# A change to a kernel

A Trainium2 kernel in raw Bass. Each change is traced through the code before it is run; then its result is given, and at the end why.

## The inputs

From the reference program:

~~~python
kernel_name = 'mk_gnn_resnorm_d2_gnn_r32_1cd0ec'
~~~

The reference program's inputs, by name, type and shape:

~~~text
x: float32 [3125, 128]
src: int32 [100000]
dst: int32 [100000]
edge_weight: float32 [100000]
L0_gnn_Ws: float32 [2, 128, 128]
L0_gnn_bs: float32 [2, 128]
L0_gnn_Wn: float32 [2, 128, 128]
L0_gnn_bn: float32 [2, 128]
L0_gnn_Wa: float32 [2, 256]
L0_gnn_ba: float32 [2]
L0_gnn_gamma: float32 [2, 128]
L0_gnn_beta: float32 [2, 128]
L1_gnn_kernel: float32 [128, 128]
L1_gnn_bias: float32 [128]
~~~

## The kernel

This version passes the check below. Parts that the changes do not touch are left out, as marked.

~~~python
from contextlib import ExitStack
import concourse.bass as bass
from concourse import mybir
ALU = mybir.AluOpType
ACT = mybir.ActivationFunctionType
AX = mybir.AxisListType
F32 = mybir.dt.float32
F16 = mybir.dt.float16
BF16 = mybir.dt.bfloat16
I32 = mybir.dt.int32
U8 = mybir.dt.uint8
EPS_NORM = 1e-5
EPS_SCORE = 1e-6
ROUND = float(3 << 22)
def gnn_kernel(nc, x, src, dst, edge_weight, Ws, bs, Wn, bn, Wa, ba, gamma, beta, kernel1, bias1, out, all_edges=None):
    N, D = x.shape
    E = src.shape[0]
    L = Ws.shape[0]
    P = 125
    T = N // P
    K = E // P
    assert N == P * T and E == P * K and D == 128
    PASSES = L + 1
    all_edges = E if all_edges is None else all_edges
    PER_BANK = 4
    BANKFULS = -(-T // PER_BANK)
    NW = D + 2
    ONE, B = D, D + 1
    WIN = 2
    GW = 25
    GP = 26
    KEYS = WIN * T
    COLS = -(-N // (WIN * P))
    GROUPS = -(-N // (WIN * GW))
    SLOTS = 128
    HV = 128
    BLOCK = 32
    NBLK = E // BLOCK
    LASTB = (E - SLOTS) // BLOCK
    SPLIT = [(0, 10), (10, 20), (20, 25)]
    CW = COLS * P * WIN
    GC = GW * WIN
    JT = 5
    JC = JT * P
    READY = [-(-(j + 1) * JC // GC) for j in range(T // JT)]
    with ExitStack() as ctx:
        def sb(name, shape, dt=F32):
            return ctx.enter_context(nc.sbuf_tensor(name, shape, dt))
        def sem(name):
            return ctx.enter_context(nc.semaphore(name))
        ps = ctx.enter_context(nc.psum_tensor("ps", [128, 8, 512], F32))
# ... lines 52 to 55 left out
        ab = sb("ab", [P, T * D])
        edgesT = sb("edgesT", [128, 5, COLS * 5 * GP], BF16)
        hot = sb("hot", [128, 2, HV + KEYS, GP], BF16)
        iota_rep = sb("iota_rep", [128, HV, GP], BF16)
        arena = sb("arena", [128, 20352])
        wideN = sb("wideN", [D, L, NW])
# ... lines 62 to 87 left out
        NB = nb[0:P, 0:T * NW].rearrange("p (t d) -> p t d", d=NW)
        accT = xa[:, 0:N]
        KW = nb[:, 0:3 * KEYS * GP].bitcast(BF16).rearrange("q (s k j w) -> q s k j w", s=2, j=3, w=GP)
        tmp = ab[:].rearrange("p (t d) -> p t d", d=D)
        HI = hot[:, :, 0:HV, :]
        KEY = hot[:, :, HV:HV + KEYS, :]
# ... lines 94 to 96 left out
        S = [score_bufs[:, j * JC:(j + 1) * JC] for j in range(2)]
        PR = [score_bufs[:, 2 * JC:3 * JC], nb[0:P, T * NW:T * NW + JC]]
        flat = arena[:]
        class Carve:
            def __init__(self):
                self.at = 0
            def __call__(self, parts, n):
                self.at += n
                assert self.at <= 20352
                return flat[0:parts, self.at - n:self.at]
# ... lines 107 to 111 left out
        C = flat[0:P, 0:-(-T * CW // 4)].bitcast(U8)[:, 0:T * CW].rearrange("p (r c) -> p r c", r=T)
        cut = Carve()
        W = [cut(P, T * 2 * P).rearrange("p (r c) -> p r c", r=T) for _ in range(2)]
        WT = [cut(P, T * P).rearrange("p (r q) -> p r q", r=T) for _ in range(2)]
# ... lines 116 to 139 left out
        COUNT_SPLIT = [(i * COLS * P // 4, (i + 1) * COLS * P // 4) for i in range(4)]
# ... lines 141 to 147 left out
        node_table = nc.dram_tensor("node_table", [N, NW], F32).ap()
        h_table = nc.dram_tensor("h_table", [N, D], F32).ap()
        a_table = nc.dram_tensor("a_table", [N, 1], F32).ap()
        x1_table = nc.dram_tensor("x1_table", [N, D], F32).ap()
        blocks = nc.dram_tensor("edge_blocks", [LASTB + 1, 3 * SLOTS], I32).ap()
# ... lines 153 to 227 left out
        LOADS = 16 * (9 * L + 2)
        NJ = T // JT
        USES = [range(l * NJ, (l + 1) * NJ + (NJ if l == L - 1 else 0)) for l in range(L)]
# ... lines 231 to 233 left out
        def is_fast(eng):
            eng.wait_ge(flag_ok, 1)
            return eng.value_load(fast_i[0:1, 0:1], min_val=0, max_val=1)
        RUN = 8
        MIX = {"vector": [0, 1, None, None], "tensor": [0, 1, 2, None, None], "scalar": [None, None, 0, 1, 2]}
        LEAD = 1
        assert GROUPS + LEAD <= 5 * COLS
        def steps_loop(eng, step, hook, mix=None, group=None, lead=0):
            for j in range(T // JT):
                G = READY[j] + lead
# ... lines 244 to 269 left out
                hook(j, 4)
        def whole(group, mix, G, slot):
            for part in mix:
                if part is not None:
                    group(G, slot, part)
        def first_groups(eng, group, mix, lead=0):
            first = READY[0] + lead
            with eng.Fori(0, first // 2) as i:
                whole(group, mix, i * 2, 0)
                whole(group, mix, i * 2 + 1, 1)
            for G in range(first // 2 * 2, first):
                whole(group, mix, G, G % 2)
        LAST = COLS - 1
        LAST_G = GROUPS - 5 * LAST
        def columns_loop(eng, body):
            body(0, 0, 5, 0)
            body(1, 1, 5, 1)
            with eng.Fori(0, (LAST - 2) // 2) as i:
                body(i * 2 + 2, 0, 5, 2)
                body(i * 2 + 3, 1, 5, 2)
            for s in range(2 + 2 * ((LAST - 2) // 2), LAST):
                body(s, s % 2, 5, 2)
            body(LAST, LAST % 2, LAST_G, 2)
        def behind_items(ks):
            items = []
            for q in range(BANKFULS):
                items += [("turn", q, k) for k in range(ks)]
                if q:
                    items.append(("product", q - 1, ks))
            return items + [("product", BANKFULS - 1, ks)]
        def column_items(ng, behind):
            builds = [("build", g, i) for g in range(ng) for i in range(3)]
            if not behind:
                return builds
            work, items, n = behind_items(2), [], 0
            for m, b in enumerate(builds):
                items.append(b)
                upto = (m + 1) * len(work) // len(builds)
                items += work[n:upto]
                n = upto
            return items
        def products_in(ng, g):
            at, found = -1, []
            for kind, a, b in column_items(ng, 1):
                if kind == "build":
                    at = a
                elif kind == "product" and at == g:
                    found.append(a)
            return found
        def span(q):
            return range(q * PER_BANK, min(T, (q + 1) * PER_BANK))
        FREE_A, FREE_AEV = 4, 3
        FREE_B = 2
        FREE_C, FREE_CEV, FREE_T, FREE_TEV, FREE_O, FREE_ADD = 4, 3, 14, 2, 7, 7
        NBU = -(-T // 3)
        U_ALL = NBU + 2 * BANKFULS
# ... lines 326 to 359 left out
                sp.wait_ge(fin_ok, q + 1)
                sp.dma_start(out.rearrange(hl, t=T)[:, t.start:t.stop, :], so[:, t.start:t.stop, :]).then_inc(out_ok, 16)
            sp.wait_ge(out_ok, 16 * BANKFULS)
            sp.wait_ge(blocks_out, 48)
        def use_of(l, j, second):
            return USES[l][2 * j + second] if l == L - 1 else USES[l][j]
        def of_group(a, j):
            return a[:, j * JT:(j + 1) * JT, :]
        def along_group(a, l):
            return a[:, l, :].unsqueeze(1).to_broadcast([P, JT, D])
        def inverse_deviation(pool, m):
            pool.wait_ge(stats_ok, m + 1)
            nc.gpsimd.tensor_tensor(rstd[:, m % 2, :], veps[:, m % 2, :], minus_half[:], ALU.pow).then_inc(rstd_ok, 1)
            pool.wait_ge(rstd_ok, m + 1)
        def pool_finish(pool, l):
            def link(ins):
                ins.then_inc(pchain, 1)
                p_steps[0] += 1
                pool.wait_ge(pchain, p_steps[0])
            def normalised(j, m):
                y, b = of_group(xs, j), m % 2
                inverse_deviation(pool, m)
                link(nc.gpsimd.tensor_tensor(y, y, mv[:, b, :, 0].unsqueeze(2).to_broadcast([P, JT, D]), ALU.subtract))
                return nc.gpsimd.tensor_tensor(y, y, rstd[:, b, :].unsqueeze(2).to_broadcast([P, JT, D]), ALU.mult)
            def outer(j):
                normalised(j, use_of(l, j, 1)).then_inc(new_x, 1)
            for j in range(NJ - 1):
                y, u = of_group(xs, j), of_group(accum, j)
                pool.wait_ge(mean_ok, l * (NJ - 1) + j + 1)
                nc.gpsimd.tensor_tensor(u, u, of_group(so, j), ALU.add).then_inc(pre_gelu, 1)
                if l == L - 1 and j:
                    outer(j - 1)
                pool.wait_ge(gelu_ok, l * NJ + j + 1)
                nc.gpsimd.tensor_tensor(y, y, u, ALU.add).then_inc(res_ok, 1)
                link(normalised(j, use_of(l, j, 0)))
                link(nc.gpsimd.tensor_tensor(y, y, along_group(gam, l), ALU.mult))
                last = nc.gpsimd.tensor_tensor(y, y, along_group(bet, l), ALU.add)
                if l < L - 1:
                    last.then_inc(new_x, 1)
                else:
                    link(last)
                    pool.wait_ge(x0_in, 16)
                    nc.gpsimd.tensor_tensor(y, y, of_group(x_in, j), ALU.add).then_inc(res_ok, 1)
            if l == L - 1:
                outer(NJ - 2)
            inverse_deviation(pool, use_of(l, NJ - 1, 0))
            if l == L - 1:
                inverse_deviation(pool, use_of(l, NJ - 1, 1))
        @block.gpsimd
        def _(pool):
            nc.gpsimd.iota(wins, pattern=[[1, COLS * P]], base=0, channel_multiplier=0, allow_small_or_imprecise_dtypes=True).then_inc(wins_ok, 1)
            nc.gpsimd.iota(small_i[:], pattern=[[1, D]], base=0, channel_multiplier=0).then_inc(iotas, 1)
            nc.gpsimd.iota(part_i[:], pattern=[[0, 1]], base=0, channel_multiplier=1).then_inc(iotas, 1)
            nc.gpsimd.iota(win_i[:], pattern=[[WIN * P, COLS]], base=0, channel_multiplier=WIN).then_inc(iotas, 1)
            nc.gpsimd.memset(edgesT[:].rearrange("q a w -> q (a w)").bitcast(I32), 0).then_inc(reps, 1)
            nc.gpsimd.iota(iota_rep[:], pattern=[[1, HV], [0, GP]], base=0, channel_multiplier=0, allow_small_or_imprecise_dtypes=True).then_inc(reps, 1)
            pool.wait_ge(blocks_out, 48)
            pool.wait_ge(bidx_ok, 1)
            for c in range(COLS):
                pool.indirect_dma_start(fetched[:, c].rearrange("p f e -> p (f e)"), None, blocks,
                                        bass.IndirectOffsetOnAxis(bidx[:, c:c + 1], 0)).then_inc(fetch_in, 16)
            nc.gpsimd.memset(minus_half[:], -0.5).then_inc(half_ok, 1)
            pool.wait_ge(half_ok, 1)
            fast = is_fast(pool)
            for l in range(PASSES):
                with pool.If(fast == 0):
                    pool.wait_ge(tab, 32 * (l + 1) if l < L else 32 * L + 16)
                    with pool.Fori(0, K) as k:
                        pool.wait_ge(g_idx[l], k * 2 + 2)
                        pool.wait_ge(g_msg[l], k + 1)
                        pool.sem_inc(g_go[l], 1)
                        if l < L:
                            pool.indirect_dma_start(rows, None, node_table, bass.IndirectOffsetOnAxis(gidx, 0)).then_inc(g_rows[l], 16)
                            pool.indirect_dma_start(a_dst, None, a_table, bass.IndirectOffsetOnAxis(aidx, 0)).then_inc(g_rows[l], 16)
                        else:
                            pool.indirect_dma_start(rows[:, 0:D], None, h_table, bass.IndirectOffsetOnAxis(gidx, 0)).then_inc(g_rows[l], 16)
                    for m in USES[l]:
                        inverse_deviation(pool, m)
                with pool.If(fast == 1):
                    if l < L:
                        pool_finish(pool, l)
                    else:
                        for m in USES[l]:
                            inverse_deviation(pool, m)
        def nb_row(r, c0, c1):
            if isinstance(r, int):
                return NB[:, r, c0:c1]
            return nb[0:P, 0:T * NW].rearrange("p (t d) -> p t d", d=NW)[:, bass.ds(r, 1), c0:c1].rearrange("p o d -> p (o d)")
        def count_group_on(pe):
            def group(G, slot, i):
                w0, w1 = SPLIT[i]
                pe.wait_ge(A_hot, G + 1)
                pe.wait_ge(A_ev, G * 3 + (i + 1))
                for w in range(w0, w1):
                    last = pe.matmul(ps[:, 4 + i, (w - w0) * KEYS:(w - w0 + 1) * KEYS], HI[:, slot, :, w],
                                     KEY[:, slot, :, w], start=True, stop=True)
                last.then_inc(A_bank, 1)
            return group
        def attention_products(pe, l, group):
            pe.sem_inc(B_mm[l], FREE_B)
            def hook(j, h):
                if h == 0 and j >= 2:
                    pe.wait_ge(B_ev[l], j - 1)
            def step(n, j, r, slot, first):
                pe.wait_ge(B_p[l], n + 1 + FREE_B)
                for k in range(JT):
                    last = pe.matmul(ps[0:P, 2 * (j % 2) + k // 3, (k % 3) * (D + 1):(k % 3 + 1) * (D + 1)],
                                     PR[slot][:, k * P:(k + 1) * P], nb_row(r, 0, D + 1),
                                     start=(first and k % 3 == 0), stop=False, skip_group_check=True)
                last.then_inc(B_mm[l], 1)
            steps_loop(pe, step, hook, MIX["tensor"], group, LEAD)
        def last_products(pe):
            pe.sem_inc(C_bank, FREE_C)
            pe.sem_inc(C_t, FREE_T)
            pe.sem_inc(C_o, FREE_O)
            def build(G, slot, i):
                w0, w1 = SPLIT[i]
                pe.wait_ge(C_hot, G + 1)
                pe.wait_ge(C_ev, G * 3 + (i + 1))
                for w in range(w0, w1):
                    for j in range(3):
                        last = pe.matmul(ps[:, i, (w - w0) * KEYS:(w - w0 + 1) * KEYS], HI[:, slot, :, w],
                                         KW[:, slot, :, j, w], start=(j == 0), stop=(j == 2))
                last.then_inc(C_bank, 1)
            def turn(par, q, k, evacs, n, bank):
                pe.wait_ge(C_ev, evacs)
                pe.wait_ge(C_tev, n + 1)
                for r in span(q):
                    last = pe.transpose(ps[0:P, bank, (r % PER_BANK) * P:(r % PER_BANK + 1) * P],
                                        W[par][:, r, k * P:(k + 1) * P], ident[0:P, 0:P])
                last.then_inc(C_t, 1)
            def product(sp, par, q, ks, turned):
                pe.wait_ge(C_tev, turned)
                if q == 0:
                    pe.wait_ge(C_h, sp + 1)
                pe.wait_ge(C_add, sp * 7 + (FREE_ADD + (q - 2 if q >= 3 else (0, -2, -1)[q])))
                n = len(span(q)) * P
                for k in range(ks):
                    last = pe.matmul(ps[:, 5 + q % 3, 0:n], hcur[:, par, k, :],
                                     WT[k][:, q * PER_BANK:q * PER_BANK + len(span(q)), :].rearrange("p r c -> p (r c)"),
                                     start=(k == 0), stop=(k == ks - 1))
                last.then_inc(C_o, 1)
            def column(s, par, ng, behind):
                for kind, a, b in column_items(ng, behind):
                    if kind == "build":
                        build(s * 5 + a, (par + a) % 2, b)
                    elif kind == "turn":
                        turn(1 - par, a, b, s * 15 + FREE_CEV, (s - 1) * 14 + (2 * a + b), 3 + b)
                    else:
                        product(s - 1, 1 - par, a, 2, (s - 1) * 14 + (2 * a + 2 + FREE_TEV))
            columns_loop(pe, column)
            for kind, a, b in behind_items(1):
                if kind == "turn":
                    turn(LAST % 2, a, b, LAST * 15 + 3 * LAST_G + FREE_CEV, LAST * 14 + a, 3 + a % 2)
                else:
                    product(LAST, LAST % 2, a, 1, LAST * 14 + a + 1 + FREE_TEV)
            pe.wait_ge(C_add, 7 * (LAST + 1) + FREE_ADD)
            for q in range(BANKFULS):
                for r in span(q):
                    last = pe.transpose(ps[0:P, q, (r % PER_BANK) * D:(r % PER_BANK + 1) * D], accT[:, r * P:(r + 1) * P], ident[:])
                last.then_inc(C_back, 1)
        def general_products(pe, l):
            def chunk(k, first):
                pe.wait_ge(g_oh[l], k + 1)
                pe.wait_ge(g_msg[l], k + 2)
                for t in range(T):
                    last = pe.matmul(ps[0:P, t // PER_BANK, (t % PER_BANK) * D:(t % PER_BANK + 1) * D], onehot[:, t, :], msg,
                                     start=(first and t % PER_BANK == 0), stop=False, skip_group_check=True)
                if l < L:
                    last = pe.matmul(ps[0:P, 7, 0:T], oh_row, oh_s, start=first, stop=False, skip_group_check=True)
                last.then_inc(g_used[l], 1)
            pe.sem_inc(g_used[l], 1)
            chunk(0, True)
            with pe.Fori(1, K) as k:
                chunk(k, False)
        @block.tensor
        def _(pe):
            count_group = count_group_on(pe)
            pe.wait_ge(consts, 1)
            for b in range(T):
                pe.wait_ge(cmp_ok, b + 1)
                for i, (w0, w1) in enumerate(COUNT_SPLIT):
                    last = pe.matmul(ps[0:1, 4 + i, 0:w1 - w0], ones16[:], cmp_[:, b, w0:w1], start=(b == 0), stop=(b == T - 1))
            last.then_inc(row_ps, 1)
            def nodes(l):
                pe.wait_ge(x_in_s, 16)
                pe.wait_ge(consts, 2)
                if l:
                    pe.wait_ge(B_ev[l - 1], NJ)
                for q in range(BANKFULS):
                    if l == 0 and q == 4:
                        pe.wait_ge(row_sb, 2)
                        for c in range(COLS):
                            last = pe.matmul(ps[0:P, 7, c:c + 1], count_row[:, c * P:(c + 1) * P], ones[0:1, 0:1],
                                             start=True, stop=True)
                        last.then_inc(cnt_ok, 1)
                    if l:
                        pe.wait_ge(new_x, (l - 1) * NJ + span(q)[-1] // JT + 1)
                    for t in span(q):
                        last = pe.transpose(ps[:, q, (t % PER_BANK) * P:(t % PER_BANK + 1) * P], xs[:, t, :], ident[0:P, 0:P])
                    last.then_inc(xt_ps, 1)
                pe.wait_ge(xt_sv, 4 * (l + 1))
                pe.wait_ge(xt_sa, 3 * (l + 1))
                pe.wait_ge(w_in, LOADS)
                if l == L:
                    for q in range(BANKFULS):
                        for t in span(q):
                            last = pe.matmul(ps[0:P, q, (t % PER_BANK) * D:(t % PER_BANK + 1) * D],
                                             xT[:, t * P:(t + 1) * P], kern[:], start=True, stop=True)
                        last.then_inc(nb_ps, 1)
                    return
                pe.wait_ge(wide_ok, L)
                for u in range(U_ALL):
                    if u >= 7:
                        pe.wait_ge(nb_sb, (NBU + BANKFULS) * l + u - 6)
                    if u < NBU:
                        for r in range(3 * u, min(T, 3 * u + 3)):
                            last = pe.matmul(ps[0:P, u % 7, (r % 3) * NW:(r % 3 + 1) * NW], xT[:, r::T], wideN[:, l, :], start=True, stop=True)
                        last.then_inc(nb_ps, 1)
                    elif u < NBU + BANKFULS:
                        for t in span(u - NBU):
                            last = pe.matmul(ps[0:P, u % 7, (t % PER_BANK) * D:(t % PER_BANK + 1) * D], xT[:, t * P:(t + 1) * P],
                                             wideS[:, l, :], start=True, stop=True)
                        last.then_inc(nb_ps, 1)
                    else:
                        q = u - NBU - BANKFULS
                        n = len(span(q)) * P
                        pe.matmul(ps[0:P, u % 7, 0:n], wa1_rep[:, l, :], xT[:, q * PER_BANK * P:q * PER_BANK * P + n],
                                  start=True, stop=True).then_inc(a_ps, 1)
            nodes(0)
            pe.wait_ge(nb_sb, NBU + BANKFULS)
            pe.wait_ge(a_sb, BANKFULS)
            for u in range(10):
                a, half = u // 2, u % 2
                pe.wait_ge(prep_ok, a + 1)
                if u >= 7:
                    pe.wait_ge(et_sb, u - 6)
                cs = range(8) if half == 0 else range(8, COLS)
                for j, c in enumerate(cs):
                    last = pe.transpose(ps[:, u % 7, :].bitcast(BF16)[:, j * 128:j * 128 + P], e_16[a][:, c, :], ident16[0:P, 0:P])
                last.then_inc(et_ps, 1)
            pe.wait_ge(caught_ok, 1)
            pe.wait_ge(bidx_ok, 1)
# ... lines 603 to 622 left out
        def gelu(act, l, j):
            act.wait_ge(pre_gelu, l * NJ + j + 1)
            u = accum[:, j * JT:(j + 1) * JT, :]
            nc.scalar.activation(u, u, ACT.Gelu).then_inc(gelu_ok, 1)
        def count_copies_on(act):
            def group(G, slot, i):
                w0, w1 = SPLIT[i]
                act.wait_ge(A_bank, G * 3 + (i + 1 + FREE_A))
                n = (w1 - w0) * WIN
                nc.scalar.copy(C[:, :, bass.ds(G * GC + WIN * w0, n)] if not isinstance(G, int) else
                               C[:, :, G * GC + WIN * w0:G * GC + WIN * w0 + n],
                               ps[0:P, 4 + i, 0:n * T].rearrange("p (c r) -> p r c", r=T)).then_inc(A_ev, 1)
            return group
        def attention_scores(act, l, group):
            def hook(j, h):
                if h == 2 and j:
                    gelu(act, l, j - 1)
            def step(n, j, r, slot, first):
                act.wait_ge(B_p[l], n + 1)
                nc.scalar.activation(S[slot], ab[:, j * JC:(j + 1) * JC], ACT.Sigmoid, bias=nb_row(r, B, B + 1)).then_inc(B_s[l], 1)
            act.wait_ge(nb_sb, (NBU + BANKFULS) * (l + 1))
            act.wait_ge(a_sb, BANKFULS * (l + 1))
            steps_loop(act, step, hook, MIX["scalar"], group)
            gelu(act, l, NJ - 1)
# ... lines 647 to 651 left out
            def build(G, g, par, i):
                w0, w1 = SPLIT[i]
                act.wait_ge(C_bank, G * 3 + (i + 1 + FREE_C))
                n = (w1 - w0) * WIN
                c0 = g * GC + WIN * w0
                nc.scalar.copy(W[par][:, :, c0:c0 + n], ps[0:P, i, 0:n * T].rearrange("p (c r) -> p r c", r=T)).then_inc(C_ev, 1)
            def turn(sp, q, k, n, bank):
                act.wait_ge(C_t, n + (1 + FREE_T))
                act.wait_ge(C_o, sp * 7 + (q + 1))
                m = len(span(q))
                nc.scalar.copy(WT[k][:, q * PER_BANK:q * PER_BANK + m, :],
                               ps[0:P, bank, 0:m * P].rearrange("p (r c) -> p r c", c=P)).then_inc(C_tev, 1)
            def rows_of_h(s, par, ks, behind):
                if behind:
                    act.wait_ge(C_o, s * 7)
                h = so[:, bass.ds(s * 2, ks), :] if not isinstance(s, int) else so[:, 2 * s:2 * s + ks, :]
                nc.scalar.copy(hcur[:, par, 0:ks, :], h).then_inc(C_h, 1)
            def column(s, par, ng, behind):
                rows_of_h(s, par, 2 if ng == 5 else 1, behind)
                if behind:
                    act.wait_ge(C_t, s * 14)
                for kind, a, b in column_items(ng, behind):
                    if kind == "build":
                        build(s * 5 + a, a, par, b)
                    elif kind == "turn":
                        turn(s - 1, a, b, (s - 1) * 14 + (2 * a + b), 3 + b)
# ... lines 678 to 681 left out
        def _(act):
# ... lines 683 to 686 left out
                act.dma_start(wa1[:, l:l + 1], Wa[l, 0:D].unsqueeze(1)).then_inc(w_in, 16)
                act.dma_start(wa2[:, l, :], Wa[l, D:2 * D].partition_broadcast(D)).then_inc(w_in, 16)
                act.dma_start(biasN[:, l, 0:D], bn[l].partition_broadcast(P)).then_inc(w_in, 16)
                act.dma_start(biasS[:, l, :], bs[l].partition_broadcast(P)).then_inc(w_in, 16)
                act.dma_start(ba_b[:, l:l + 1], ba[l:l + 1].partition_broadcast(P)).then_inc(w_in, 16)
                act.dma_start(gam[:, l, :], gamma[l].partition_broadcast(P)).then_inc(w_in, 16)
                act.dma_start(bet[:, l, :], beta[l].partition_broadcast(P)).then_inc(w_in, 16)
            act.dma_start(kern[:], kernel1).then_inc(w_in, 16)
            act.dma_start(bi1[:], bias1.partition_broadcast(P)).then_inc(w_in, 16)
            def nodes(l):
                for q in range(1, BANKFULS, 2):
                    n = len(span(q)) * P
                    act.wait_ge(xt_ps, l * BANKFULS + q + 1)
                    nc.scalar.copy(xT[:, q * PER_BANK * P:q * PER_BANK * P + n], ps[:, q, 0:n]).then_inc(xt_sa, 1)
                if l == L:
                    for q in range(BANKFULS):
                        t = span(q)
                        act.wait_ge(nb_ps, (NBU + BANKFULS) * L + q + 1)
                        nc.scalar.copy(so[:, t.start:t.stop, :], ps[0:P, q, 0:len(t) * D].rearrange("p (t d) -> p t d", d=D)).then_inc(h_sb, 1)
                    return
                act.wait_ge(w_in, LOADS)
                act.wait_ge(cmp_ok, T)
                for q in range(BANKFULS):
                    n = len(span(q)) * P
                    act.wait_ge(a_ps, l * BANKFULS + q + 1)
                    nc.scalar.activation(ab[:, q * PER_BANK * P:q * PER_BANK * P + n], ps[0:P, (q + NBU + BANKFULS) % 7, 0:n], ACT.Identity,
                                         bias=ba_b[:, l:l + 1]).then_inc(a_sb, 1)
            act.wait_ge(row_ps, 1)
            for i in (2, 3):
                w0, w1 = COUNT_SPLIT[i]
                last = nc.scalar.copy(count_row[:, w0:w1], ps[0:1, 4 + i, 0:w1 - w0])
            last.then_inc(row_sb, 1)
            nodes(0)
            act.wait_ge(reps, 1)
            for u in range(10):
                a, half = u // 2, u % 2
                c0, c1 = (0, 8) if half == 0 else (8, COLS)
                act.wait_ge(et_ps, u + 1)
                nc.scalar.copy(edgesT[:, a, c0 * 5 * GP:c1 * 5 * GP].rearrange("q (c g w) -> q c g w", g=5, w=GP)[:, :, :, 0:GW],
                               ps[:, u % 7, :].bitcast(BF16)[:, 0:(c1 - c0) * 128].rearrange("q (c w) -> q c w", w=128)[:, :, 0:P]
                               .rearrange("q c (g w) -> q c g w", w=GW)).then_inc(et_sb, 1)
            act.sem_inc(A_ev, FREE_AEV)
            act.wait_ge(prep_ok, 5)
            count_copies = count_copies_on(act)
            first_groups(act, count_copies, MIX["scalar"])
            fast = is_fast(act)
            for l in range(PASSES):
                if l:
                    nodes(l)
                with act.If(fast == 1):
                    if l < L:
                        attention_scores(act, l, count_copies if l == 0 else None)
                    else:
                        last_copies(act)
                if l < L:
                    with act.If(fast == 0):
                        with act.Fori(0, K) as k:
                            act.wait_ge(g_rows[l], k * 32 + 32)
                            nc.scalar.activation(score, rows[:, B:B + 1], ACT.Sigmoid, bias=a_dst).then_inc(g_score[l], 1)
                        for j in range(NJ):
                            gelu(act, l, j)
        def statistics(dve, link, y, m, n):
            for t in range(n):
                last = nc.vector.bn_stats(stats[:, t, :], y[:, t, :])
            link(last)
            for t in range(n):
                last = nc.vector.bn_aggr(mv[:, m % 2, t, :], stats[:, t, :])
            link(last)
            nc.vector.tensor_scalar(veps[:, m % 2, :], mv[:, m % 2, :, 1], EPS_NORM, None, ALU.add).then_inc(stats_ok, 1)
        def normalise(dve, y, m, n):
            dve.wait_ge(rstd_ok, m + 1)
            for t in range(n):
                last = nc.vector.tensor_scalar(y[:, t, :], y[:, t, :], mv[:, m % 2, t, 0:1], rstd[:, m % 2, t:t + 1],
                                               ALU.subtract, ALU.mult)
            return last
        def finish_mean(dve, link, l, j, parts, banks_free, by_pool=False):
            u = accum[:, j * JT:(j + 1) * JT, :]
            for sums, scores, t, n in parts:
                last = nc.vector.tensor_scalar(den[:, t:t + n], scores, EPS_SCORE, None, ALU.add)
            link(last)
            d = den[:, parts[0][2]:parts[0][2] + JT]
            link(nc.vector.reciprocal(d, d))
            for sums, scores, t, n in parts:
                last = nc.vector.tensor_tensor(accum[:, t:t + n, :], sums, den[:, t:t + n].unsqueeze(2).to_broadcast([P, n, D]), ALU.mult)
            link(last)
            dve.sem_inc(banks_free, 1)
            if by_pool:
                dve.sem_inc(mean_ok, 1)
            else:
                nc.vector.tensor_tensor(u, u, of_group(so, j), ALU.add).then_inc(pre_gelu, 1)
        def finish_residual(dve, link, l, j):
            x_j, u = xs[:, j * JT:(j + 1) * JT, :], accum[:, j * JT:(j + 1) * JT, :]
            dve.wait_ge(gelu_ok, l * NJ + j + 1)
            link(nc.vector.tensor_tensor(x_j, x_j, u, ALU.add))
            statistics(dve, link, x_j, use_of(l, j, 0), JT)
        def finish_norm(dve, link, l, j):
            x_j = xs[:, j * JT:(j + 1) * JT, :]
            link(normalise(dve, x_j, use_of(l, j, 0), JT))
            link(nc.vector.tensor_tensor(x_j, x_j, gam[:, l, :].unsqueeze(1).to_broadcast([P, JT, D]), ALU.mult))
            last = nc.vector.tensor_tensor(x_j, x_j, bet[:, l, :].unsqueeze(1).to_broadcast([P, JT, D]), ALU.add)
            if l < L - 1:
                last.then_inc(new_x, 1)
                return
            link(last)
            dve.wait_ge(x0_in, 16)
            link(nc.vector.tensor_tensor(x_j, x_j, x_in[:, j * JT:(j + 1) * JT, :], ALU.add))
            statistics(dve, link, x_j, use_of(l, j, 1), JT)
        def finish_outer(dve, l, j):
            if l == L - 1:
                normalise(dve, xs[:, j * JT:(j + 1) * JT, :], use_of(l, j, 1), JT).then_inc(new_x, 1)
        def gathered(a, G):
            if isinstance(G, int):
                return edgesT[:, a, G * GP:(G + 1) * GP].unsqueeze(1)
            return edgesT[:, a, bass.ds(G * GP, GP)].unsqueeze(1)
        def count_onehots_on(dve):
            def group(G, slot, part):
                if part == 0:
                    dve.wait_ge(A_bank, G * 3 + 1)
                    nc.vector.tensor_tensor(HI[:, slot], gathered(0, G).to_broadcast([128, HV, GP]), iota_rep[:], ALU.is_equal)
                    return
                nc.vector.tensor_tensor(KEY[:, slot], gathered(1, G).to_broadcast([128, KEYS, GP]), iota_rep[:, 0:KEYS, :],
                                        ALU.is_equal).then_inc(A_hot, 1)
            return group
        def attention_weights(dve, l, link, group):
            dve.sem_inc(B_p[l], FREE_B)
            def pool_statistics(j, second):
                n = 2 if l == L - 1 else 1
                dve.wait_ge(res_ok, l * (NJ - 1) + n * j + second + 1)
                if n == 1 and j >= 2:
                    dve.wait_ge(new_x, j - 1)
                if second and j >= 1:
                    dve.wait_ge(new_x, l * NJ + j)
                statistics(dve, link, of_group(xs, j), use_of(l, j, second), JT)
            def mean(j):
                dve.wait_ge(B_mm[l], (j + 1) * T + FREE_B)
                parts = []
                for b, t, n in ((2 * (j % 2), j * JT, 3), (2 * (j % 2) + 1, j * JT + 3, 2)):
                    v = ps[0:P, b, 0:n * (D + 1)].rearrange("p (t d) -> p t d", d=D + 1)
                    parts.append((v[:, :, 0:D], v[:, :, D], t, n))
                finish_mean(dve, link, l, j, parts, B_ev[l], by_pool=j < NJ - 1)
            def hook(j, h):
                if h == 0 and group is not None:
                    dve.wait_ge(A_ev, 3 * READY[j] + FREE_AEV)
                if h == 1 and j:
                    mean(j - 1)
                    if l == L - 1 and j > 1:
                        pool_statistics(j - 2, 1)
                if h == 3 and j:
                    pool_statistics(j - 1, 0)
            def step(n, j, r, slot, first):
                dve.wait_ge(B_s[l], n + 1)
                dve.wait_ge(B_mm[l], n + 1)
                c = C[:, r, j * JC:(j + 1) * JC] if isinstance(r, int) else C[:, bass.ds(r, 1), j * JC:(j + 1) * JC].rearrange("p o c -> p (o c)")
                nc.vector.tensor_tensor(PR[slot], S[slot], c, ALU.mult).then_inc(B_p[l], 1)
            steps_loop(dve, step, hook, MIX["vector"], group, LEAD)
            mean(NJ - 1)
            if l == L - 1:
                pool_statistics(NJ - 2, 1)
            if l < L - 1:
                dve.wait_ge(new_x, l * NJ + NJ - 2)
            finish_residual(dve, link, l, NJ - 1)
            if l == L - 1:
                dve.wait_ge(new_x, l * NJ + NJ - 1)
            finish_norm(dve, link, l, NJ - 1)
            finish_outer(dve, l, NJ - 1)
        def last_onehots(dve):
            dve.sem_inc(C_add, FREE_ADD)
            def build(G, slot):
                dve.wait_ge(C_bank, G * 3 + 1)
                nc.vector.tensor_tensor(KEY[:, slot], gathered(1, G).to_broadcast([128, KEYS, GP]), iota_rep[:, 0:KEYS, :],
                                        ALU.is_equal).then_inc(C_key, 1)
                nc.vector.tensor_tensor(HI[:, slot], gathered(0, G).to_broadcast([128, HV, GP]), iota_rep[:], ALU.is_equal)
                dve.wait_ge(C_key, G + 1)
                nc.vector.tensor_tensor(KW[:, slot], KEY[:, slot].unsqueeze(2).to_broadcast([128, KEYS, 3, GP]),
                                        (edgesT[:, 2:5, G * GP:(G + 1) * GP] if isinstance(G, int) else edgesT[:, 2:5, bass.ds(G * GP, GP)]).unsqueeze(1).to_broadcast([128, KEYS, 3, GP]),
                                        ALU.mult).then_inc(C_hot, 1)
            def add(sp, q):
                n = len(span(q)) * P
                part = accT[:, q * PER_BANK * P:q * PER_BANK * P + n]
                dve.wait_ge(C_o, sp * 7 + (q + 1 + FREE_O))
                dve.wait_ge(C_add, sp * 7 + (q + 1))
                nc.vector.tensor_tensor(part, part, ps[:, 5 + q % 3, 0:n], ALU.add).then_inc(C_add, 1)
            def column(s, par, ng, behind):
                for g in range(ng):
                    build(s * 5 + g, (par + g) % 2)
                    if g and behind:
                        for q in products_in(ng, g - 1):
                            add(s - 1, q)
                    if g == 0 and behind == 2:
                        for q in products_in(5, 4):
                            add(s - 2, q)
            columns_loop(dve, column)
            for q in products_in(LAST_G, LAST_G - 1):
                add(LAST - 1, q)
            for q in range(BANKFULS):
                add(LAST, q)
        def general_sums(dve, l):
            def link(ins):
                ins.then_inc(g_chain, 1)
                g_steps[0] += 1
                dve.wait_ge(g_chain, g_steps[0])
            if l == 0:
                dve.wait_ge(g_in, 48)
                for ids, parts, m in ((src_i, src_hl, T), (dst_i, dst_tl, P)):
                    link(nc.vector.tensor_copy(parts[:, 1, :], ids))
                    link(nc.vector.tensor_scalar(parts[:, 0, :], parts[:, 1, :], -(m - 1) / 2, 1.0 / m, ALU.add, ALU.mult))
                    link(nc.vector.tensor_scalar(parts[:, 0, :], parts[:, 0, :], ROUND, -ROUND, ALU.add, ALU.add))
                    link(nc.vector.scalar_tensor_tensor(parts[:, 1, :], parts[:, 0, :], -float(m), parts[:, 1, :], ALU.mult, ALU.add))
            dve.sem_inc(g_msg[l], 1)
            g_i = src_i if l < L else dst_i
            row, blk = (dst_tl[:, 1, :], dst_tl[:, 0, :]) if l < L else (src_hl[:, 0, :], src_hl[:, 1, :])
            with dve.Fori(0, K) as k:
                nc.vector.tensor_copy(gidx, g_i[:, bass.ds(k, 1)]).then_inc(g_idx[l], 1)
                nc.vector.tensor_copy(aidx, dst_i[:, bass.ds(k, 1)]).then_inc(g_idx[l], 1)
                dve.wait_ge(g_used[l], k + 1)
                nc.vector.tensor_scalar(oh_row, iota_f[0:P, 0:P], row[:, bass.ds(k, 1)], None, ALU.is_equal).then_inc(g_hot[l], 1)
                nc.vector.tensor_scalar(oh_blk, iota_f[0:P, 0:T], blk[:, bass.ds(k, 1)], None, ALU.is_equal).then_inc(g_hot[l], 1)
                dve.wait_ge(g_hot[l], k * 2 + 2)
                nc.vector.tensor_tensor(onehot, oh_row.unsqueeze(1).to_broadcast([P, T, P]), oh_blk.unsqueeze(2).to_broadcast([P, T, P]),
                                        ALU.mult).then_inc(g_oh[l], 1)
                if l < L:
                    dve.wait_ge(g_score[l], k + 1)
                    nc.vector.tensor_scalar(oh_s, oh_blk, score, None, ALU.mult)
                    nc.vector.tensor_scalar(msg, rows[:, 0:D], score, None, ALU.mult).then_inc(g_msg[l], 1)
                else:
                    dve.wait_ge(g_rows[l], k * 16 + 16)
                    nc.vector.tensor_scalar(msg, rows[:, 0:D], wgt[:, bass.ds(k, 1)], None, ALU.mult).then_inc(g_msg[l], 1)
            dve.wait_ge(g_used[l], K + 1)
            if l == L:
                dve.sem_inc(C_back, BANKFULS)
                return
            for q in range(BANKFULS):
                t = span(q)
                nc.vector.tensor_copy(accum[:, t.start:t.stop, :], ps[0:P, q, 0:len(t) * D].rearrange("p (t d) -> p t d", d=D))
            link(nc.vector.tensor_copy(general_scores, ps[0:P, 7, 0:T]))
            for j in range(NJ):
                finish_mean(dve, link, l, j, [(accum[:, j * JT:(j + 1) * JT, :], general_scores[:, j * JT:(j + 1) * JT], j * JT, JT)], B_ev[l])
                finish_residual(dve, link, l, j)
                finish_norm(dve, link, l, j)
                finish_outer(dve, l, j)
        @block.vector
        def _(dve):
            steps = [0]
            def link(ins):
                ins.then_inc(dchain, 1)
                steps[0] += 1
                dve.wait_ge(dchain, steps[0])
            dve.wait_ge(wins_ok, 1)
            dve.wait_ge(samp_in, 16)
            link(nc.vector.tensor_scalar(samp[:], samp_i[:, :, 0], 1.0 / WIN, None, ALU.mult))
            nc.vector.memset(ones16[:], 1.0).then_inc(consts, 1)
            for b in range(T):
                nc.vector.tensor_scalar(cmp_[:, b, :], wins, samp[:, b:b + 1], None, ALU.is_gt).then_inc(cmp_ok, 1)
            link(nc.vector.memset(ones[:], 1.0))
            link(nc.vector.memset(mv[:].rearrange("p a t c -> p (a t c)"), 0.0))
            dve.wait_ge(iotas, 3)
            link(nc.vector.tensor_copy(iota_f[:], small_i[:]))
            link(nc.vector.tensor_copy(part[:], part_i[:]))
            link(nc.vector.tensor_copy(first_t[:], win_i[:]))
            link(nc.vector.tensor_scalar(ident[:], iota_f[:], part[:], None, ALU.is_equal))
            link(nc.vector.tensor_copy(ident16[:], ident[:]))
            dve.sem_inc(consts, 1)
            dve.wait_ge(row_ps, 1)
            for i in (0, 1):
                w0, w1 = COUNT_SPLIT[i]
                last = nc.vector.tensor_copy(count_row[:, w0:w1], ps[0:1, 4 + i, 0:w1 - w0])
            last.then_inc(row_sb, 1)
            dve.wait_ge(cnt_ok, 1)
            link(nc.vector.tensor_scalar(bidx_f[:], ps[0:P, 7, 0:COLS], -1.0, 0.0, ALU.add, ALU.max))
            nc.vector.tensor_scalar(bidx[:], bidx_f[:], float(LASTB), None, ALU.min).then_inc(bidx_ok, 1)
            dve.wait_ge(w_in, LOADS)
            for l in range(L):
                link(nc.vector.tensor_tensor_reduce(prod, wideN[:, l, 0:D], wa2[:, l, :], 1.0, 0.0, ALU.mult, ALU.add, wideN[:, l, B:B + 1]))
                link(nc.vector.tensor_tensor_reduce(prod[0:P, :], biasN[:, l, 0:D], wa2[0:P, l, :], 1.0, 0.0, ALU.mult, ALU.add, biasN[:, l, B:B + 1]))
                link(nc.vector.memset(wideN[:, l, ONE:ONE + 1], 0.0))
                link(nc.vector.memset(biasN[:, l, ONE:ONE + 1], 1.0))
                link(nc.vector.memset(wa1_rep[:, l, :], 1.0))
                nc.vector.tensor_scalar(wa1_rep[:, l, :], wa1_rep[:, l, :], wa1[:, l:l + 1], None, ALU.mult).then_inc(wide_ok, 1)
            def nodes(l):
                for q in range(0, BANKFULS, 2):
                    n = len(span(q)) * P
                    dve.wait_ge(xt_ps, l * BANKFULS + q + 1)
                    nc.vector.tensor_copy(xT[:, q * PER_BANK * P:q * PER_BANK * P + n], ps[:, q, 0:n]).then_inc(xt_sv, 1)
                if l == L:
                    return
                for u in range(NBU):
                    n = min(3, T - 3 * u)
                    dve.wait_ge(nb_ps, l * (NBU + BANKFULS) + u + 1)
                    nc.vector.tensor_tensor(NB[:, 3 * u:3 * u + n, :], ps[0:P, u % 7, 0:n * NW].rearrange("p (t d) -> p t d", d=NW),
                                            biasN[:, l, :].unsqueeze(1).to_broadcast([P, n, NW]), ALU.add).then_inc(nb_sb, 1)
                for q in range(BANKFULS):
                    u, t = NBU + q, span(q)
                    dve.wait_ge(nb_ps, l * (NBU + BANKFULS) + u + 1)
                    nc.vector.tensor_tensor(so[:, t.start:t.stop, :], ps[0:P, u % 7, 0:len(t) * D].rearrange("p (t d) -> p t d", d=D),
                                            biasS[:, l, :].unsqueeze(1).to_broadcast([P, len(t), D]), ALU.add).then_inc(nb_sb, 1)
            nodes(0)
            f0, f1, f2, f3 = e_f
# ... lines 984 to 989 left out
            link(nc.vector.tensor_copy(f2, fetched[:, :, 1, :]))
            link(nc.vector.tensor_tensor(f2, f2, first_t[:].unsqueeze(2).to_broadcast([P, COLS, SLOTS]), ALU.subtract))
            nc.vector.scalar_tensor_tensor(e_16[1], f2, float(T), f0, ALU.mult, ALU.add).then_inc(prep_ok, 1)
            link(nc.vector.tensor_scalar(f3, f2, -(WIN - 1) / 2, None, ALU.add))
# ... lines 994 to 1029 left out
            for q in range(BANKFULS + 1):
                if q < BANKFULS:
# ... lines 1032 to 1035 left out
                    link(nc.vector.tensor_tensor(y, ps[0:P, q, 0:n * D].rearrange("p (t d) -> p t d", d=D),
                                                 bi1[:].unsqueeze(1).to_broadcast([P, n, D]), ALU.add))
                    link(nc.vector.scalar_tensor_tensor(y, y, 0.0, tmp[:, t.start:t.stop, :], ALU.max, ALU.add))
                    statistics(dve, link, y, m, n)
# ... lines 1040 to 1042 left out
_INS = ['x', 'src', 'dst', 'edge_weight', 'L0_gnn_Ws', 'L0_gnn_bs', 'L0_gnn_Wn', 'L0_gnn_bn', 'L0_gnn_Wa', 'L0_gnn_ba',
        'L0_gnn_gamma', 'L0_gnn_beta', 'L1_gnn_kernel', 'L1_gnn_bias']
def kernel(**inputs):
# ... lines 1046 to 1051 left out
    for name in _INS:
        a = _np.ascontiguousarray(inputs[name])
        arrays[f"in_{name}_dram"] = a
        args.append(nc.dram_tensor(f"in_{name}_dram", a.shape, _mybir.dt.from_np(a.dtype), kind="ExternalInput").ap())
    out = nc.dram_tensor("out_dram", (3125, 128), _mybir.dt.float32, kind="ExternalOutput").ap()
# ... lines 1057 to 1060 left out
~~~

## The check

Each version is built for the chip and then run in the instruction-level simulator with its race detector on. The run must end, and the outputs must be finite and agree with the reference within bounds. A version can fail by a data race, a semaphore race, a deadlock, NaN or inf, wrong values, a read of memory that it has not written, or a refusal by the build. The simulator fills memory that was never written with NaN and refuses most reads of bytes that still belong to an earlier tile. The race detector takes semaphore waits and drains, with what follows from them, as order. Queue order serves between TensorE's matmuls and transposes, except in the row-tile case below; on another engine it does not order a compute instruction's write after an earlier compute instruction's read, whatever the distance. It also counts as data races, when nothing orders them, two engines on one PSUM bank and 32-partition quadrant, reads included; two matmuls from different row tiles of one tiling mode into one bank and quadrant; and two Pool instructions in which different Q7 cores both read or both write the same 16 partitions, the cores being counted from each operand's start partition. A wait on an engine's compute instruction covers its earlier compute instructions. Most reads of SBUF or PSUM bytes last written under another tensor's name are refused, padding included.

## Change 1, to the kernel above

~~~diff
--- before.py
+++ after.py
@@ -804,7 +804,7 @@
                     dve.wait_ge(A_bank, G * 3 + 1)
                     nc.vector.tensor_tensor(HI[:, slot], gathered(0, G).to_broadcast([128, HV, GP]), iota_rep[:], ALU.is_equal)
                     return
-                nc.vector.tensor_tensor(KEY[:, slot], gathered(1, G).to_broadcast([128, KEYS, GP]), iota_rep[:, 0:KEYS, :],
+                nc.vector.tensor_tensor(KEY[:, slot, 0:25], gathered(1, G).to_broadcast([128, 25, GP]), iota_rep[:, 0:25, :],
                                         ALU.is_equal).then_inc(A_hot, 1)
             return group
         def attention_weights(dve, l, link, group):
@@ -853,7 +853,7 @@
             dve.sem_inc(C_add, FREE_ADD)
             def build(G, slot):
                 dve.wait_ge(C_bank, G * 3 + 1)
-                nc.vector.tensor_tensor(KEY[:, slot], gathered(1, G).to_broadcast([128, KEYS, GP]), iota_rep[:, 0:KEYS, :],
+                nc.vector.tensor_tensor(KEY[:, slot, 0:25], gathered(1, G).to_broadcast([128, 25, GP]), iota_rep[:, 0:25, :],
                                         ALU.is_equal).then_inc(C_key, 1)
                 nc.vector.tensor_tensor(HI[:, slot], gathered(0, G).to_broadcast([128, HV, GP]), iota_rep[:], ALU.is_equal)
                 dve.wait_ge(C_key, G + 1)
~~~

### Trace

1. Hunk 1, `count_onehots_on`: the VectorE write into `KEY[:, slot]` shrinks from KEYS keys to `KEY[:, slot, 0:25]`, with `gathered(1, G)` broadcast to 25 and `iota_rep[:, 0:25, :]`; the A_hot increment stays. Hunk 2, `build` in `last_onehots`: the same narrowing, with the C_key increment kept. Tensors touched are hot, edgesT and iota_rep. No PSUM bank, wait or shape declaration is changed.

2. Sizes. `out` has 3125 rows and P = 125, so T = 25. `KEYS = WIN * T` gives 50, COLS = 13, GROUPS = ceil(3125/50) = 63, JC = 625 and GC = 50, so READY[0] = 13. hot is [128, 2, 178, 26] bf16, where HI is rows 0..127 of each slot and KEY is rows 128..177. After the change a build fills rows 128..152 of its slot, and rows 153..177 stay outside the write. In slot 0 that is elements 3978 to 4627 on each partition, 1300 bytes; slot 1 has as many.

3. Are the narrowed operands legal? Output, broadcast input and iota slice are all [128, 25, 26] bf16, on the same 128 partitions. The slice at 0:25 is contiguous within the slot. Both SBUF inputs start at partition 0. The build has nothing to refuse here, and no space grows.

4. Are keys 25..49 unneeded? The key is built by `nc.vector.scalar_tensor_tensor(e_16[1], f2, float(T), f0, ALU.mult, ALU.add)`. With T = 25 and two window offsets for f2, keys in 25..49 belong to the second node of each window. The upper half is therefore meaningful, so dropping it removes counts for every second node even if the bytes held zeros.

5. Who reads the upper half? In `count_group_on`: `KEY[:, slot, :, w]` is the moving operand, and its destination is `ps[:, 4 + i, (w - w0) * KEYS:(w - w0 + 1) * KEYS]`. That is all 50 columns, 128 partitions, stepping 26 elements. For G = 0, slot 0, part 0, w = 0 the read covers rows 128..177, including the 25 rows not written. Part 0 has w = 0..9, 500 columns, within a bank.

6. Does another line write those bytes first? The printed writers of hot are the HI builds (rows 0..127) and the two KEY builds (rows 128..152 now). The printed memsets cover edgesT, ones, ones16, mv, minus_half, wide columns and wa1_rep; none covers hot. The carved buffers come from `flat`, the arena, a different tensor. KW lies in nb, not hot. Some setup lines and steps_loop are left out, so an unseen fill cannot be inspected; no printed line supplies one.

7. Schedule of the first read. The TensorE group waits `A_hot, G + 1` and `A_ev, G * 3 + (i + 1)`. A_hot = 1 comes from the narrowed write itself, and ScalarE's `act.sem_inc(A_ev, FREE_AEV)` gives 3, so for G = 0 all parts are allowed. Slot 1 at G = 1 meets the same hole; a middle group such as G = 6 reuses slot 0, whose upper half is still untouched; G = 62 is no different. The waits are satisfied on every schedule, so no hang precedes the read.

8. Does narrowing open a race? The KEY write covers a subset of its former bytes. The part 0 wait `A_bank, G * 3 + 1` and the A_hot increment keep their places. In the last layer C_key still reaches G + 1 before the KW multiply. Semaphore counts are unchanged, so races and deadlock close.

9. The last layer repeats the fault: `KEY[:, slot].unsqueeze(2).to_broadcast([128, KEYS, 3, GP])` reads 50 keys, half of them outside the narrowed write, and KW carries that into the three-term products. The count groups reach it much earlier.

10. What follows in the data? The unwritten bytes are NaN in the simulator, so columns 25..49 of each window would be NaN in PSUM banks 4 to 6, before ScalarE copies them into the uint8 C. The read itself stands ahead of both NaN and wrong counts.

11. Weighing: the read of never-written KEY rows 25..49 by the first counting matmul is certain on every schedule. NaN on the way is its immediate consequence, and lost second-node counts come after. The forecast is a refusal or failure on unwritten memory, with NaN as the nearest alternative label.

Verdict before the run: it reads memory that it has not written, or goes out of bounds (chance of passing: 2 in 100).

### Result

The version read memory that it had not written, or went out of bounds.

~~~text
RuntimeError: Attempt to read data for sbuf tensor hot (id: 12) accessed memory that's partially uninitialized
~~~

## Why change 1 failed

Another version passed the same check. Against the failing version:

~~~diff
--- before.py
+++ after.py
@@ -477,9 +477,9 @@
                 pe.wait_ge(C_hot, G + 1)
                 pe.wait_ge(C_ev, G * 3 + (i + 1))
                 for w in range(w0, w1):
-                    for j in range(3):
+                    for j in range(2):
                         last = pe.matmul(ps[:, i, (w - w0) * KEYS:(w - w0 + 1) * KEYS], HI[:, slot, :, w],
-                                         KW[:, slot, :, j, w], start=(j == 0), stop=(j == 2))
+                                         KW[:, slot, :, j, w], start=(j == 0), stop=(j == 1))
                 last.then_inc(C_bank, 1)
             def turn(par, q, k, evacs, n, bank):
                 pe.wait_ge(C_ev, evacs)
@@ -804,7 +804,7 @@
                     dve.wait_ge(A_bank, G * 3 + 1)
                     nc.vector.tensor_tensor(HI[:, slot], gathered(0, G).to_broadcast([128, HV, GP]), iota_rep[:], ALU.is_equal)
                     return
-                nc.vector.tensor_tensor(KEY[:, slot, 0:25], gathered(1, G).to_broadcast([128, 25, GP]), iota_rep[:, 0:25, :],
+                nc.vector.tensor_tensor(KEY[:, slot], gathered(1, G).to_broadcast([128, KEYS, GP]), iota_rep[:, 0:KEYS, :],
                                         ALU.is_equal).then_inc(A_hot, 1)
             return group
         def attention_weights(dve, l, link, group):
@@ -853,7 +853,7 @@
             dve.sem_inc(C_add, FREE_ADD)
             def build(G, slot):
                 dve.wait_ge(C_bank, G * 3 + 1)
-                nc.vector.tensor_tensor(KEY[:, slot, 0:25], gathered(1, G).to_broadcast([128, 25, GP]), iota_rep[:, 0:25, :],
+                nc.vector.tensor_tensor(KEY[:, slot], gathered(1, G).to_broadcast([128, KEYS, GP]), iota_rep[:, 0:KEYS, :],
                                         ALU.is_equal).then_inc(C_key, 1)
                 nc.vector.tensor_tensor(HI[:, slot], gathered(0, G).to_broadcast([128, HV, GP]), iota_rep[:], ALU.is_equal)
                 dve.wait_ge(C_key, G + 1)
~~~

The rule comes from the check and the message: most reads of SBUF bytes that nothing has written are refused, a matmul's operand among them. `KEY = hot[:, :, HV:HV + KEYS, :]` has `KEYS = WIN * T` = 50 rows per slot, rows 128..177 of `hot`. The change writes only `KEY[:, slot, 0:25]`, rows 128..152, so rows 153..177 (25 × 26 = 650 bf16 elements, 1300 bytes per partition and slot) have no printed writer.

`count_group_on` still passes `KEY[:, slot, :, w]` to the matmul, 50 columns into `ps[:, 4 + i, ...]`. Its wait `A_hot, G + 1` is met by the narrowed write itself, so the read of half-written rows follows on every schedule, which fits "partially uninitialized" for `hot`. The message names no instruction; the first counting matmul is the likely one. The KW multiply in `last_onehots` would read the same hole.

The passing version writes `KEY[:, slot]` with all KEYS rows in both builders. That cures the fault: every byte of `KEY` that is read is written by the instruction the reader waits for. Its other hunk drops the third term of the last layer's products (`range(2)`); it changes which parts of `KW`, in `nb`, are read and leaves every access to `KEY` as it was, so it does not bear on the message.

A chip would be harmed, by the code: leftover bytes would serve as keys 25..49, `rearrange("p (c r) -> p r c", r=T)` carries those columns into C and W, and the comparisons for them are never computed. Not run.

The trace in hindsight. The cause is the right one. Step 5 decided it, finding that the matmul takes all 50 key columns while step 2 leaves 25 rows unwritten; step 7 showed that the waits cannot hold that read back. Recounted: 153 × 26 = 3978, 178 × 26 − 1 = 4627, 1300 bytes, GROUPS 63, READY[0] 13. The list of memsets in step 6 leaves out the one of `biasN`, which does not cover `hot` either.

Step 6 rested partly on left-out lines for a fill of `hot`; the message settles that no full fill precedes the read. Step 4 leaned on the left-out preparation of f0 and on f2, whose lines are printed, staying at 0 or 1; the result does not test it. Step 9's second reader comes after the count groups, so the run most likely stopped before it; the passing version has no such hole, since its second builder also writes all KEYS rows.

To carry over. When a change narrows the slice that a builder writes, compare it with the extent every reader of that tensor still takes, and look for another writer of the remainder; a satisfied semaphore does not show that all the bytes were written.
